# Shorter project-phase tail, a deeper attention software pipeline, and a reordered start of the mix phase

A Trainium2 kernel in raw Bass, reviewed for correctness before it was run.

## The reference

~~~python
import numpy as np
import jax
import jax.numpy as jnp
def _softmax(x, axis=-1):
    return jax.nn.softmax(x, axis=axis)
def _gelu(x):
    return jax.nn.gelu(x, approximate=True)
def _silu(x):
    return jax.nn.silu(x)
def _sigmoid(x):
    return jax.nn.sigmoid(x)
def _layernorm(x, axis=-1, eps=1e-05):
    m = jnp.mean(x, axis=axis, keepdims=True)
    v = jnp.var(x, axis=axis, keepdims=True)
    return (x - m) / jnp.sqrt(v + eps)
def _scatter_add(tgt, idx, src, axis=0):
    return tgt.at[idx].add(src)
def _segment_sum(src, seg, n):
    return jax.ops.segment_sum(src, seg, n)
kernel_name = 'mk_adaln_d1_jaxref_r4_b22d1f'
def setup_inputs(seed: int=0):
    np.random.seed(seed)
    _w = jnp.asarray
    def _L0_attn_setup():
        import jax, jax.numpy as jnp
        import numpy as np
        IGNORE = -100000.0
        key = jax.random.key(seed)
        ks = jax.random.split(key, 5)
        b, s, d_model = (4, 512, 512)
        n_q, n_kv, d_head = (32, 8, 64)
        std = 0.02
        return {'normalized_resid_pre': jax.random.normal(ks[0], (b, s, d_model), jnp.float32), 'W_Q': jax.random.normal(ks[1], (n_q, d_model, d_head), jnp.float32) * std, 'W_K': jax.random.normal(ks[2], (n_kv, d_model, d_head), jnp.float32) * std, 'W_V': jax.random.normal(ks[3], (n_kv, d_model, d_head), jnp.float32) * std, 'W_O': jax.random.normal(ks[4], (n_kv, d_head, d_model), jnp.float32) * std}
    _L0_attn_in = _L0_attn_setup()
    def _L0_ffn_setup():
        import jax, jax.numpy as jnp
        import numpy as np
        B, S, H, E, D, K = (2, 512, 512, 8, 512, 2)
        key = jax.random.key(seed)
        ks = jax.random.split(key, 4)
        return {'x': jax.random.normal(ks[0], (B, S, H), jnp.float32), 'router_w': jax.random.normal(ks[1], (H, E), jnp.float32) / np.sqrt(H).astype(np.float32), 'router_b': jnp.zeros((E,), jnp.float32), 'expert_w': jax.random.normal(ks[2], (E, H, D), jnp.float32) / np.sqrt(H).astype(np.float32), 'expert_b': jnp.zeros((E, D), jnp.float32), 'out_w': jax.random.normal(ks[3], (D, D), jnp.float32) / np.sqrt(D).astype(np.float32), 'out_b': jnp.zeros((D,), jnp.float32)}
    _L0_ffn_in = _L0_ffn_setup()
    _L0_c = _w((lambda *s: np.random.randn(*s).astype(np.float32) * 0.05)(1, 512))
    _L0_wmod = _w((lambda *s: np.random.randn(*s).astype(np.float32) * 0.05)(512, 6 * 512) * 512 ** (-0.5))
    _d = {'L0_attn_normalized_resid_pre': _L0_attn_in['normalized_resid_pre'], 'L0_attn_W_Q': _L0_attn_in['W_Q'], 'L0_attn_W_K': _L0_attn_in['W_K'], 'L0_attn_W_V': _L0_attn_in['W_V'], 'L0_attn_W_O': _L0_attn_in['W_O'], 'L0_ffn_router_w': _L0_ffn_in['router_w'], 'L0_ffn_router_b': _L0_ffn_in['router_b'], 'L0_ffn_expert_w': _L0_ffn_in['expert_w'], 'L0_ffn_expert_b': _L0_ffn_in['expert_b'], 'L0_ffn_out_w': _L0_ffn_in['out_w'], 'L0_ffn_out_b': _L0_ffn_in['out_b'], 'L0_c': _L0_c, 'L0_wmod': _L0_wmod}
    _x0 = _d['L0_attn_normalized_resid_pre']
    _d['L0_attn_normalized_resid_pre'] = jax.random.normal(jax.random.fold_in(jax.random.key(seed), 1), (1, 4096, 512), dtype=_x0.dtype)
    del _x0
    return _d
def reference(L0_attn_normalized_resid_pre, L0_attn_W_Q, L0_attn_W_K, L0_attn_W_V, L0_attn_W_O, L0_ffn_router_w, L0_ffn_router_b, L0_ffn_expert_w, L0_ffn_expert_b, L0_ffn_out_w, L0_ffn_out_b, L0_c, L0_wmod):
    def _L0_attn_ref(normalized_resid_pre, W_Q, W_K, W_V, W_O):
        import jax, jax.numpy as jnp
        import numpy as np
        IGNORE = -100000.0
        x = normalized_resid_pre
        b, s, _ = x.shape
        n_kv, d_head = (W_K.shape[0], W_K.shape[2])
        n_q = W_Q.shape[0]
        g = n_q // n_kv
        q = jnp.einsum('bpd,hdk->bphk', x, W_Q)
        k = jnp.einsum('bpd,ndk->bpnk', x, W_K)
        v = jnp.einsum('bpd,ndk->bpnk', x, W_V)
        gq = q.reshape(b, s, n_kv, g, d_head).transpose(0, 1, 3, 2, 4)
        scores = jnp.einsum('bqgnh,bknh->bnqk', gq, k) / jnp.sqrt(jnp.float32(d_head))
        causal = jnp.triu(jnp.ones((s, s), dtype=bool), k=1)
        scores = jnp.where(causal, IGNORE, scores)
        pattern = jax.nn.softmax(scores, axis=-1)
        z = jnp.einsum('bknh,bnqk->bqnh', v, pattern)
        attn_out = jnp.einsum('bqnh,nhd->bqd', z, W_O)
        return attn_out
    def _L0_ffn_ref(x, router_w, router_b, expert_w, expert_b, out_w, out_b):
        import jax, jax.numpy as jnp
        import numpy as np
        B, S, H, E, D, K = (2, 512, 512, 8, 512, 2)
        num_experts = expert_w.shape[0]
        router_logits = jnp.einsum('bsh,he->bse', x, router_w) + router_b
        router_probs = jax.nn.softmax(router_logits, axis=-1)
        top_k_probs, top_k_indices = jax.lax.top_k(router_probs, K)
        top_k_probs = top_k_probs / jnp.sum(top_k_probs, axis=-1, keepdims=True)
        onehot = jax.nn.one_hot(top_k_indices, num_experts, dtype=x.dtype)
        gates = jnp.einsum('bsk,bske->bse', top_k_probs, onehot)
        expert_out = jax.nn.gelu(jnp.einsum('bsh,ehd->ebsd', x, expert_w) + expert_b[:, None, None, :])
        combined = jnp.einsum('bse,ebsd->bsd', gates, expert_out)
        return jnp.einsum('bsd,df->bsf', combined, out_w) + out_b
    x = L0_attn_normalized_resid_pre
    mod = (_silu(L0_c) @ L0_wmod).reshape(L0_c.shape[0], 6, 1, -1)
    sa, ca, ga, sb, cb, gb = (mod[:, 0], mod[:, 1], mod[:, 2], mod[:, 3], mod[:, 4], mod[:, 5])
    ga = (2 * (ga >= 0) - 1) * jnp.maximum(jnp.abs(ga), 0.25)
    gb = (2 * (gb >= 0) - 1) * jnp.maximum(jnp.abs(gb), 0.25)
    h = _layernorm(x, axis=-1) * (1 + ca) + sa
    x = x + ga * _L0_attn_ref(h, L0_attn_W_Q, L0_attn_W_K, L0_attn_W_V, L0_attn_W_O)
    h = _layernorm(x, axis=-1) * (1 + cb) + sb
    x = x + gb * _L0_ffn_ref(h, L0_ffn_router_w, L0_ffn_router_b, L0_ffn_expert_w, L0_ffn_expert_b, L0_ffn_out_w, L0_ffn_out_b)
    return x
_drawn_inputs = setup_inputs
def setup_inputs(seed=0):
    import zlib
    import numpy as np
    out = dict(_drawn_inputs(seed))
    spreads = {'L0_ffn_router_b': (0.0, 1.677),
     'L0_ffn_expert_b': (0.0, 2.0),
     'L0_ffn_out_b': (0.0, 1.078)}
    factors = {'L0_attn_W_Q': 8.0, 'L0_attn_W_K': 8.0, 'L0_attn_W_V': 8.0, 'L0_attn_W_O': 8.0}
    for name, (base, spread) in spreads.items():
        noise = np.random.default_rng([zlib.crc32(name.encode()), seed]).standard_normal(out[name].shape)
        drawn = base * np.exp(spread * noise) if base else spread * noise
        out[name] = jnp.asarray(drawn.astype(out[name].dtype))
    for name, factor in factors.items():
        out[name] = (out[name] * factor).astype(out[name].dtype)
    return out
~~~

## The kernel before

This version passed the check below.

Parts that the change does not touch are left out, as marked.

~~~python
import math
from contextlib import ExitStack
import concourse.bass as bass
from concourse import mybir
F32 = mybir.dt.float32
F32R = mybir.dt.float32r
BF16 = mybir.dt.bfloat16
I32 = mybir.dt.int32
U32 = mybir.dt.uint32
FP16 = mybir.dt.float16
ALU = mybir.AluOpType
ACT = mybir.ActivationFunctionType
AX = mybir.AxisListType
P = 128
S = 4096
D = 512
C = D // P
BLK = 512
NB = S // BLK
TPB = BLK // P
HEADS = 8
GROUP = 4
DH = 64
PAIRS = HEADS // 2
KT = S // P
E = 8
NTILE = -(-((2 * S - E) // P + E) // 4) * 4
EPS = 1e-5
VHI, VMID, VONE, VLO = 0, DH, 2 * DH, 2 * DH + 1
VW = 3 * DH + 2
NEG = -1e30
SCALE = 1.0 / math.sqrt(DH)
P_SHIFT = 4 * math.log(2.0) / SCALE
# ... lines 34 to 39 left out
def project_phase(nc, io, sh):
    with ExitStack() as ctx:
        def sb(name, shape, dt):
            return ctx.enter_context(nc.sbuf_tensor(name, shape, dt))
        def sem(name):
            return ctx.enter_context(nc.semaphore(name))
        RAW = 4
# ... lines 47 to 69 left out
        QR = 4
        qh = [sb(f"qh{i}", [P, BLK], F32R) for i in range(QR)]
        ql = [sb(f"ql{i}", [P, BLK], F32R) for i in range(QR)]
        VR = 2
        vt = [sb(f"vt{i}", [P, HEADS, VW], BF16) for i in range(VR)]
        vr = [sb(f"vr{i}", [P, HEADS, DH], F32) for i in range(VR)]
        tp = [ctx.enter_context(nc.psum_tensor(f"tp{i}", [P, 512], F32)) for i in range(2)]
        NACC = 6
        acc = [ctx.enter_context(nc.psum_tensor(f"acc{i}", [P, 512], F32)) for i in range(NACC)]
# ... lines 79 to 111 left out
        NQK = 2 * PAIRS
        NIT = NQK + TPB
        HALF = NIT // 2
        X1_AFTER = 5
        PIECES = ([("mod", 0), ("mod", 1), ("wk", 0)] + [("wq", c) for c in range(C)]
                  + [("wv", 0)] + [("mod", m) for m in range(2, 6)])
        AT = {p: n for n, p in enumerate(PIECES)}
# ... lines 119 to 123 left out
        def _(sp):
            sp.dma_start(craw[:, :], io.c).then_inc(c_in, 16)
            sp.dma_start(xb[0][:, :, :], io.x[0]).then_inc(x_in[0], 16)
            for n, (kind, i) in enumerate(PIECES):
                if n >= RAW:
                    sp.wait_ge(raw_free[n % RAW], n // RAW)
                src = {"mod": io.wmod, "wk": io.wk, "wv": io.wv, "wq": io.wq}[kind][i]
                sp.dma_start(raw[n % RAW][:, :, :], src).then_inc(raw_in[n % RAW], 16)
                if n == X1_AFTER:
                    sp.dma_start(xb[1][:, :, :], io.x[1]).then_inc(x_in[1], 16)
# ... lines 134 to 174 left out
        CONST = 9 + VR
        @block.scalar
        def _(act):
# ... lines 178 to 197 left out
            def high_parts(b, lo, hi):
                for n in range(lo, hi):
# ... lines 200 to 205 left out
                    else:
# ... lines 207 to 209 left out
                        act.activation(vt[k][:, :, VHI:VHI + DH],
                                       acc[n % NACC][:, :].rearrange("p (h d) -> p h d", h=HEADS),
                                       ACT.Copy).then_inc(hi_out, 1)
                        act.wait_ge(acc_read, NACC + b * NIT + n + 1)
                        act.activation(vt[k][:, :, VMID:VMID + DH], vr[k][:, :, :], ACT.Copy)\
# ... lines 215 to 218 left out
            def weights_high(w, kind):
                k, n = slot(kind)
                act.wait_ge(raw_in[k], n)
                act.activation(w[:, :, :], raw[k][:, :, :], ACT.Copy).then_inc(w_hi, 1)
            weights_high(wkh, "wk")
            for c in range(C):
                act.wait_ge(w_sum, c + 1)
                act.activation(wqh[:, c, :], wsum[2 + c % 2][:, :], ACT.Copy).then_inc(w_hi, 1)
            weights_high(wvh, "wv")
            def step(b, s, ahead):
# ... lines 229 to 241 left out
        def _(dve):
# ... lines 243 to 268 left out
            def low_parts(b, lo, hi):
                for n in range(lo, hi):
# ... lines 271 to 276 left out
                    else:
                        t = n - NQK
                        k = t % VR
                        dve.tensor_tensor(vr[k][:, :, :],
                                          acc[n % NACC][:, :].rearrange("p (h d) -> p h d",
                                                                        h=HEADS),
                                          vt[k][:, :, VHI:VHI + DH], ALU.subtract)\
                           .then_inc(acc_read, 1)
                        dve.wait_ge(v_mid, b * TPB + t + 1)
                        dve.tensor_tensor(vt[k][:, :, VLO:VLO + DH], vr[k][:, :, :],
                                          vt[k][:, :, VMID:VMID + DH], ALU.subtract)\
                           .then_inc(v_ready, 1)
            dve.wait_ge(c_exp, 1)
# ... lines 290 to 298 left out
            layer_norm(0, 0, 16)
            def mod_sections(ms, bank0, cols):
                for i, m in enumerate(ms):
                    dve.wait_ge(mod_mm, m + 1)
                    dve.tensor_copy(mrow[i][:, :], acc[bank0 + i][:, :]).then_inc(mod_row, 1)
                for i, (col, dst, add) in enumerate(cols):
                    dve.wait_ge(col_mm, col + 1)
                    dve.tensor_scalar_add(dst[:, :], acc[bank0 + len(ms) + i][:, ::P], add)\
                       .then_inc(col_done, 1)
            mod_sections([0, 1], 0, [(0, sa, 0.0), (1, ca1, 1.0)])
            low_h(0, 0)
            def weights_low(w, wh, kind, high_parts_made):
                k, n = slot(kind)
                dve.wait_ge(raw_in[k], n)
                dve.wait_ge(w_hi, high_parts_made)
                dve.tensor_tensor(w[:, :, :], raw[k][:, :, :], wh[:, :, :].bitcast(F32),
                                  ALU.subtract).then_inc(raw_free[k], 1)
            weights_low(wkl, wkh, "wk", 1)
            for c in range(C):
                k, n = slot("wq", c)
                dve.wait_ge(raw_in[k], n)
                g = raw[k][:, :, :].rearrange("p a (b g d) -> p (a b) g d", g=GROUP, d=DH)
                def out(t):
                    return t[:, :].rearrange("p (n d) -> p n d", d=DH)
# ... lines 323 to 330 left out
                dve.wait_ge(w_sum, c + 1)
                dve.wait_ge(w_hi, 2 + c)
                dve.tensor_tensor(wql[:, c, :], wsum[2 + c % 2][:, :],
                                  wqh[:, c, :].bitcast(F32), ALU.subtract).then_inc(w_lo, 1)
            weights_low(wvl, wvh, "wv", C + 2)
            def step(b, s, ahead, x_count):
                if ahead:
                    layer_norm(b + 1, 1 - s, x_count)
                low_parts(b, 0, HALF)
                if ahead:
                    low_h(b + 1, 1 - s)
                low_parts(b, HALF, NIT)
            with dve.Fori(0, NB // 2 - 1) as it:
                step(2 * it, 0, True, it * 16 + 16)
                step(2 * it + 1, 1, True, it * 16 + 32)
            step(NB - 2, 0, True, NB // 2 * 16)
            step(NB - 1, 1, False, 0)
            mod_sections([2, 3, 4, 5], 0, [])
            dve.wait_ge(mod_row, 6)
            dve.tensor_copy(sh.sb[:, :], mrow[1][:, :]).then_inc(g_chain, 1)
            dve.tensor_scalar_add(sh.cb1[:, :], mrow[2][:, :], 1.0).then_inc(g_chain, 1)
            n = 2
            for i, dst in ((0, sh.ga), (3, sh.gb)):
                g = mrow[i]
                dve.wait_ge(mod_row, 3 + i)
                dve.tensor_scalar(gneg[:, :], g[:, :], -1.0, None, ALU.mult).then_inc(g_chain, 1)
                dve.tensor_scalar(gsgn[:, :], g[:, :], 0.0, 2.0, ALU.is_ge, ALU.mult)\
                   .then_inc(g_chain, 1)
                dve.wait_ge(g_chain, n + 2)
                dve.tensor_tensor(gabs[:, :], g[:, :], gneg[:, :], ALU.max).then_inc(g_chain, 1)
                dve.wait_ge(g_chain, n + 3)
                dve.tensor_scalar(gneg[:, :], gabs[:, :], 0.25, None, ALU.max)\
                   .then_inc(g_chain, 1)
                dve.wait_ge(g_chain, n + 4)
                dve.scalar_tensor_tensor(dst[:, :], gsgn[:, :], -1.0, gneg[:, :], ALU.add,
                                         ALU.mult).then_inc(g_chain, 1)
                n += 5
                dve.wait_ge(g_chain, n)
        @block.tensor
        def _(pe):
            def mod_section(m, bank):
                k, n = slot("mod", m)
                pe.wait_ge(raw_in[k], n)
                for c in range(C):
                    last = pe.matmul(acc[bank][:, :], cwide[:, c, :], raw[k][:, c, :],
                                     start=(c == 0), stop=(c == C - 1))
                last.then_inc(mod_mm, 1)
                pe.wait_ge(mod_mm, m + 1)
                pe.sem_inc(raw_free[k], 1)
            def column(row, bank, row_count):
                pe.wait_ge(mod_row, row_count)
                for c in range(C):
                    last = pe.transpose(acc[bank][:, c * P:(c + 1) * P],
                                        mrow[row][:, c * P:(c + 1) * P], sh.identf[:, :])
                last.then_inc(col_mm, 1)
            def transposes(b):
# ... lines 387 to 396 left out
            def products(b, s, lo, hi):
                pe.wait_ge(h_low, 2 + (b + 1) * C)
                for n in range(lo, hi):
                    pe.wait_ge(acc_read, b * NIT + n + 1)
                    if n == PAIRS:
                        pe.wait_ge(w_lo, C)
                    if n == NQK:
                        wait_weights("wv")
                    if n < NQK:
                        wh, wl = (wkh, wkl) if n < PAIRS else (wqh, wql)
                        j = n % PAIRS * P
                        last = three_terms(pe, acc[n % NACC][:, :],
                                           lambda c: wh[:, c, j:j + P], lambda c: wl[:, c, j:j + P],
                                           lambda c: hh[s][:, c, :], lambda c: hl[s][:, c, :])
                    else:
                        j = (n - NQK) * P
                        last = three_terms(pe, acc[n % NACC][:, :],
                                           lambda c: hh[s][:, c, j:j + P],
                                           lambda c: hl[s][:, c, j:j + P],
# ... lines 416 to 424 left out
            for m in range(2):
                mod_section(m, m)
            for m in range(2):
                column(m, 2 + m, m + 1)
            transposes(0)
            pe.wait_ge(col_done, 2)
            wait_weights("wk")
            with pe.Fori(0, NB // 2 - 1) as it:
                for s in range(2):
                    step(2 * it + s, s, True)
            for s in range(2):
                step(NB - 2 + s, s, s == 0)
            pe.wait_ge(acc_read, NACC + NB * NIT)
            for m in range(2, 6):
                mod_section(m, m - 2)
LAG = 3
CAP = (1, 2, 3, 2)
NEXT = 2
TAIL = 2
LEAD = 6
POOL_EVERY = 4
def attention_schedule():
    steps, first, last = [], [], []
    for head in range(2):
        for j in range(NB):
            first.append(len(steps))
            tiles = list(range(TPB * (j + 1)))
            if j > 0:
                full, short = tiles[:-TPB + 1], tiles[-TPB + 1:]
                tiles = full[:-1] + short[:-TAIL] + full[-1:] + short[-TAIL:]
            steps += [(head * NB + j, head, j, kt, max(0, kt - TPB * j)) for kt in tiles]
            last.append(len(steps) - 1)
    def items(u):
        return ([("max", u, q, kb) for q in range(TPB) for kb in range(u % NB + 1)]
                + [("row", u)])
    units = len(first)
    todo = [(max(0, first[u] - LEAD), it) for u in range(NEXT, units) for it in items(u)]
    todo += [(len(steps) - 1, it) for u in range(units, units + NEXT) for it in items(u)]
    carried = [[] for _ in steps]
    for g in reversed(range(len(steps))):
        while todo and todo[-1][0] >= g and (len(carried[g]) < CAP[steps[g][4]] or g == 0):
            carried[g].insert(0, todo.pop()[1])
    return steps, first, last, [it for u in range(NEXT) for it in items(u)], carried
def attend_phase(nc, io, sh):
    STEPS, FIRST, LAST, AHEAD, CARRIED = attention_schedule()
    ORDER = AHEAD + [it for c in CARRIED for it in c]
    NG = len(STEPS)
    NU = len(FIRST)
    ST, SQ = 3, 3
    NI = -(-(len(ORDER) - len(AHEAD)) // SQ) * SQ
    LEFT = NI - (len(ORDER) - len(AHEAD))
    with ExitStack() as ctx:
        def sb(name, shape, dt):
            return ctx.enter_context(nc.sbuf_tensor(name, shape, dt))
        def sem(name):
            return ctx.enter_context(nc.semaphore(name))
# ... lines 481 to 483 left out
        PR = 6
# ... lines 485 to 493 left out
        st = [ctx.enter_context(nc.psum_tensor(f"st{i}", [P, BLK], F32)) for i in range(ST)]
        zp = ctx.enter_context(nc.psum_tensor("zp", [P, TPB, 256], F32))
        sq = [ctx.enter_context(nc.psum_tensor(f"sq{i}", [P, BLK], F32)) for i in range(SQ)]
# ... lines 497 to 515 left out
        LOADS = 7
        PARTS = ((0, slice(0, NEXT * BLK)), (0, slice(NEXT * BLK, S)), (1, slice(0, S)))
        ROW_FILLS = {NEXT: 1, NB: 2}
# ... lines 519 to 524 left out
        NPOOL = lows(NG - 1, True)
        NDVE = NG - NPOOL
# ... lines 527 to 557 left out
        def _(pool):
# ... lines 559 to 570 left out
            with pool.Fori(0, PAIRS) as pair:
# ... lines 572 to 586 left out
                for g in range(NG):
                    if by_pool(g):
                        pool.wait_ge(exp_done, ST + pair * NG + g + 1)
                        pool.tensor_tensor(plo[g % PR][:, :], p32[g % PR][:, :],
                                           phi[g % PR][:, :], ALU.subtract)\
# ... lines 592 to 596 left out
        def _(act):
# ... lines 598 to 600 left out
            with act.Fori(0, PAIRS) as pair:
                def copy_z(u, half):
                    act.wait_ge(pv_done, PR + pair * NG + LAST[u] - (0 if half else TAIL) + 1)
                    if half == 0:
                        act.wait_ge(z_ready, pair * NU + u + 1)
# ... lines 606 to 608 left out
                for g in range(NG):
                    w = width(g)
                    scores = st[g % ST][:, 0:w] if w > P else st[g % ST][:, P:2 * P]
                    act.wait_ge(st_done, pair * NG + g + 1)
                    act.wait_ge(pv_done, pair * NG + g + 1)
                    act.activation(phi[g % PR][:, 0:w], scores, ACT.Exp, scale=SCALE)
                    act.activation(p32[g % PR][:, 0:w], scores, ACT.Exp, scale=SCALE)\
                       .then_inc(exp_done, 1)
                    for half in range(2):
                        back = LAG - TAIL * (1 - half)
# ... lines 619 to 623 left out
        def _(dve):
# ... lines 625 to 649 left out
            def low_p(pair, g):
                w = width(g)
                if not by_pool(g):
                    dve.wait_ge(exp_done, ST + pair * NG + g + 1)
                    dve.tensor_tensor(plo[g % PR][:, 0:w], p32[g % PR][:, 0:w],
                                      phi[g % PR][:, 0:w], ALU.subtract).then_inc(plo_dve, 1)
            def inverse_sums(pair, u):
                dve.wait_ge(z_copied, 2 + 2 * (pair * NU + u) + 2)
# ... lines 658 to 684 left out
        def _(pe):
            pe.sem_inc(pv_done, PR)
            def item(pair, n):
# ... lines 688 to 690 left out
                if n == 0:
                    pe.wait_ge(early_in, LOADS * 16)
                elif it == ("max", NEXT, 0, 0) or it[0] == "max" and j == 0 and it[2:] == (0, 0):
                    pe.wait_ge(kqv_in[head % 2], (pair + 1 + head // 2) * (LOADS * 16))
                if it[0] == "max" and it[2:] == (0, 0) and u in ROW_FILLS:
                    pe.wait_ge(k1_fill, ROW_FILLS[u] + 1)
                    pe.wait_ge(q1_fill, ROW_FILLS[u])
                head %= 2
                pe.wait_ge(sq_read, pair * NI + n + 1)
                if it[0] == "max":
                    q, kb = it[2:]
                    w = BLK if kb < j else (q + 1) * P
                    wide = max(w, 2 * P)
                    last = pe.matmul(sq[n % SQ][:, 0:wide],
# ... lines 705 to 707 left out
                    if kb == j:
                        last = pe.matmul(sq[n % SQ][:, w - P:w], sh.identb[:, :],
                                         sh.mask_qk[:, :], start=False, stop=True)
                else:
                    pe.wait_ge(m4_done, pair * NU + u + 1)
                    for q in range(TPB):
# ... lines 714 to 716 left out
            def scores(g):
# ... lines 718 to 729 left out
                last.then_inc(st_done, 1)
            def p_v_waits(pair, g):
                if by_pool(g):
                    pe.wait_ge(plo_pool, pair * NPOOL + lows(g, True))
                else:
                    pe.wait_ge(plo_dve, pair * NDVE + lows(g, False))
            def p_v(pair, g):
                u, head, j, kt, q0 = STEPS[g]
                for q in range(q0, TPB):
                    c = (q - q0) * P
                    if g == FIRST[u] and q % 2 == 0:
                        pe.wait_ge(z_copied, 2 * (pair * NU + u) + q // 2 + 1)
                    pe.matmul(zp[:, q, 0:VW - 1], phi[g % PR][:, c:c + P],
                              v[head][:, kt, 0:VW - 1], start=(kt == 0 and q % 2 == 0),
                              stop=False, skip_group_check=True)
                    last = pe.matmul(zp[:, q, 0:VONE + 1], plo[g % PR][:, c:c + P],
                                     v[head][:, kt, 0:VONE + 1], start=False,
                                     stop=(g == LAST[u]), skip_group_check=True)
                last.then_inc(pv_done, 1)
            def iteration(pair, final):
                n = len(AHEAD)
                for g in range(NG):
                    u = STEPS[g][0]
                    if g == FIRST[u]:
                        pe.wait_ge(sq_read, SQ + pair * NI + ORDER.index(("row", u)) + 1)
                    if g >= LAG:
                        p_v_waits(pair, g - LAG)
                    else:
                        pe.wait_ge(exp_done, pair * NG + g + 1)
                    scores(g)
                    for m in range(n, n + len(CARRIED[g])):
                        if not (final and ORDER[m][1] >= NU):
                            item(pair, m)
                    n += len(CARRIED[g])
                    if g >= LAG:
                        p_v(pair, g - LAG)
                for g in range(NG - LAG, NG):
                    p_v_waits(pair, g)
                    p_v(pair, g)
                if LEFT and not final:
                    pe.sem_inc(sq_done, LEFT)
            for n in range(len(AHEAD)):
                item(0, n)
            pe.wait_ge(k1_fill, 1)
            pe.wait_ge(q1_first, 1)
            with pe.Fori(0, PAIRS - 1) as pair:
                iteration(pair, False)
            iteration(PAIRS - 1, True)
def mix_phase(nc, io, sh):
    with ExitStack() as ctx:
        def sb(name, shape, dt):
            return ctx.enter_context(nc.sbuf_tensor(name, shape, dt))
        def sem(name):
            return ctx.enter_context(nc.semaphore(name))
        def bank(name, shape=(P, 512)):
            return ctx.enter_context(nc.psum_tensor(name, list(shape), F32))
        raw = sb("mraw", [P, C, 512], F32)
        woh, wol = (sb(n, [P, C, D], F32R) for n in ("woh", "wol"))
        rw = sb("rw", [P, C, E], F32)
        rwh, rwl = (sb(n, [P, C, E], F32R) for n in ("rwh", "rwl"))
# ... lines 790 to 802 left out
        th = [bank(f"th{i}") for i in range(2)]
        acc = [bank(f"macc{i}") for i in range(2)]
        lgt = sb("lgt", [E, BLK], F32)
        lg = bank("lg")
        lt = bank("lt", (P, TPB, E))
        w_in = [sem(f"mw_in{i}") for i in range(3)]
        small_in = sem("small_in")
        z_in = sem("z_in")
        x_in = [sem(f"mx_in{i}") for i in range(2)]
        we_in = sem("we_in")
        w_scaled = sem("w_scaled")
        ow_scaled = sem("ow_scaled")
        ow_hi = sem("ow_hi")
        ow_lo = sem("ow_lo")
        w_hi = sem("mw_hi")
        w_lo = sem("mw_lo")
        obg_done = sem("obg_done")
        tz_done = sem("tz_done")
# ... lines 821 to 830 left out
        h_done = sem("h_done")
        x1o_done = sem("x1o_done")
        x1_sent = sem("x1_sent")
        th_done = sem("th_done")
        h_high = sem("h_high2")
        h_low = sem("h_low2")
        h_sent = sem("h_sent")
        lg_done = sem("lg_done")
        lg_read = sem("lg_read")
        lt_done = sem("lt_done")
        lt_seen = sem("lt_seen")
        lt_read = sem("lt_read")
        block = ctx.enter_context(nc.Block())
        @block.sync
        def _(sp):
            sp.dma_start(raw[:, :, :], io.wo).then_inc(w_in[0], 16)
            sp.dma_start(z[:, :, :], io.z_scr[0]).then_inc(z_in, 16)
            sp.dma_start(xt[0][:, :, :], io.x[0]).then_inc(x_in[0], 16)
            sp.dma_start(rw[:, :, :], io.rw).then_inc(w_in[2], 16)
            sp.dma_start(rb[:, :], io.rb).then_inc(small_in, 16)
            sp.dma_start(ob[:, :], io.ob.broadcast_to([P, D])).then_inc(small_in, 16)
            sp.dma_start(xt[1][:, :, :], io.x[1]).then_inc(x_in[1], 16)
            sp.wait_ge(tz_done, C)
            sp.dma_start(z[:, :, :], io.z_scr[1]).then_inc(z_in, 16)
            sp.wait_ge(w_lo, 1)
            sp.dma_start(raw[:, :, :], io.ow).then_inc(w_in[1], 16)
            sp.wait_ge(tz_done, 2 * C)
            sp.dma_start(z[:, :, :], io.z_scr[2]).then_inc(z_in, 16)
            def step(b, s, e, more_x, more_z):
                sp.wait_ge(h_done, b + 1)
                sp.dma_start(io.h_scr[bass.ds(b * BLK, BLK), :].rearrange("(t p) d -> p t d", p=P),
                             h[:, :, :]).then_inc(h_sent, 16)
                sp.wait_ge(x1o_done, b + 1)
                sp.dma_start(io.x1_scr[b], xt[s][:, :, :]).then_inc(x1_sent, 16)
                if more_z:
                    sp.wait_ge(tz_done, (b + 3) * C)
                    sp.dma_start(z[:, :, :], io.z_scr[b + 3]).then_inc(z_in, 16)
                if more_x:
                    sp.wait_ge(x1_sent, (b + 1) * 16)
                    sp.dma_start(xt[s][:, :, :], io.x[b + 2]).then_inc(x_in[s], 16)
# ... lines 871 to 881 left out
        def _(pool):
            pool.wait_ge(small_in, 32)
            pool.tensor_tensor(ob[:, :], ob[:, :], sh.gb[:, :], ALU.mult).then_inc(obg_done, 1)
            pool.wait_ge(obg_done, 1)
            def residual(b, s):
# ... lines 887 to 891 left out
            for c in range(C):
                last = pool.tensor_tensor(raw[:, c, :], raw[:, c, :], sh.gb[:, :], ALU.mult)
            last.then_inc(ow_scaled, 1)
            residual(0, 0)
            residual(1, 1)
            pool.wait_ge(ow_hi, 1)
            pool.tensor_tensor(sh.owl[:, :, :], raw[:, :, :], sh.owh[:, :, :].bitcast(F32),
                               ALU.subtract).then_inc(ow_lo, 1)
            with pool.Fori(1, NB // 2) as it:
                for s in range(2):
                    residual(2 * it + s, s)
        @block.scalar
        def _(act):
            act.sem_inc(h_sent, 16)
            act.sem_inc(lg_read, 1)
            act.sem_inc(lt_read, 1)
            for c in range(C):
                act.wait_ge(w_scaled, c + 1)
                act.activation(woh[:, c, :], raw[:, c, :], ACT.Copy).then_inc(w_hi, 1)
            def z_high_part(b, s, c):
                if c == 0 and not (isinstance(b, int) and b < 2):
                    act.wait_ge(acc_done, (b - 1) * TPB)
                act.wait_ge(tz_done, b * C + c + 1)
                act.activation(zh[s][:, c, :], tz[c % 2][:, :], ACT.Copy).then_inc(z_high, 1)
            def deviation(b):
                act.wait_ge(mv_done, b + 1)
                act.activation(sd[:, :], mv[:, :, 1], ACT.Sqrt, bias=sh.eps[:, 0:1])\
                   .then_inc(sd_done, 1)
            def h_high_part(b, c):
                if c == 0:
                    act.wait_ge(lg_done, b)
                act.wait_ge(th_done, b * C + c + 1)
                act.activation(hh[:, c, :], th[c % 2][:, :], ACT.Copy).then_inc(h_high, 1)
            def logits_by_token(b):
                act.wait_ge(lt_done, b + 1)
                act.activation(sh.logits[:, bass.ds(b * TPB, TPB), :], lt[:, :, :], ACT.Copy)\
                   .then_inc(lt_read, 1)
            def logits(b):
                act.wait_ge(lg_done, b + 1)
                act.activation(lgt[:, :], lg[0:E, :], ACT.Identity, bias=rb[:, 0:1])\
                   .then_inc(lg_read, 1)
            def step(b, s, z, h, r):
                if h:
                    deviation(b - 1)
                if z:
# ... lines 937 to 940 left out
                if h:
                    h_high_part(b - 1, 0)
                if z:
                    z_high_part(b + 1, 1 - s, 2)
                if h:
                    h_high_part(b - 1, 1)
                if z:
                    z_high_part(b + 1, 1 - s, 3)
                if h:
                    h_high_part(b - 1, 2)
                    h_high_part(b - 1, 3)
                if r:
                    logits_by_token(b - 2)
            for c in range(C):
                z_high_part(0, 0, c)
            act.wait_ge(w_in[2], 16)
            act.activation(rwh[:, :, :], rw[:, :, :], ACT.Copy).then_inc(w_hi, 1)
            act.wait_ge(small_in, 32)
            step(0, 0, True, False, False)
            step(1, 1, True, True, False)
            act.wait_ge(ow_scaled, 1)
            act.activation(sh.owh[:, :, :], raw[:, :, :], ACT.Copy).then_inc(ow_hi, 1)
            act.preload_act_table(ACT.Sqrt)
            with act.Fori(1, NB // 2 - 1) as it:
                for s in range(2):
                    step(2 * it + s, s, True, True, True)
            for s in range(2):
                step(NB - 2 + s, s, s == 0, True, True)
            step(NB, 0, False, True, True)
            logits(NB - 1)
            logits_by_token(NB - 1)
        @block.vector
        def _(dve):
            dve.sem_inc(z_low, 2)
            dve.sem_inc(x1_done, 2)
            dve.sem_inc(h_low, 2)
            def z_low_part(b, s, c):
                dve.wait_ge(z_high, b * C + c + 1)
                dve.tensor_tensor(zl[s][:, c, :], tz[c % 2][:, :], zh[s][:, c, :].bitcast(F32),
                                  ALU.subtract).then_inc(z_low, 1)
            def residual(b, s, t):
                dve.wait_ge(acc_done, b * TPB + t + 1)
                dve.tensor_tensor(xt[s][:, t, :], acc[t % 2][:, :], xt[s][:, t, :], ALU.add)\
                   .then_inc(x1_done, 1)
                dve.wait_ge(x1_done, 2 + b * TPB + t + 1)
                dve.bn_stats(bst[:, t, :], xt[s][:, t, :]).then_inc(bn_done, 1)
            def layer_norm(b, s):
# ... lines 988 to 993 left out
                for t in range(TPB):
                    dve.scalar_tensor_tensor(xhat[:, t, :], xt[s][:, t, :], mv[:, t, 0:1],
                                             sh.cb1[:, :], ALU.subtract, ALU.mult)\
                       .then_inc(xhat_done, 1)
                dve.wait_ge(sd_done, b + 1)
                dve.reciprocal(rstd[:, :], sd[:, :]).then_inc(rstd_done, 1)
                dve.wait_ge(rstd_done, b + 1)
                dve.wait_ge(xhat_done, b * TPB + TPB)
                if not isinstance(b, int) or b > 0:
                    dve.wait_ge(th_done, b * C)
                dve.wait_ge(h_sent, b * 16 + 16)
# ... lines 1005 to 1008 left out
            def h_low_part(b, c):
                dve.wait_ge(h_high, b * C + c + 1)
                dve.tensor_tensor(hl[:, c, :], th[c % 2][:, :], hh[:, c, :].bitcast(F32),
                                  ALU.subtract).then_inc(h_low, 1)
            def step(b, s, z, o, h, x_count):
                if h:
                    layer_norm(b - 1, 1 - s)
                if o:
                    dve.wait_ge(x_in[s], x_count)
                for t in range(TPB):
                    if z:
                        z_low_part(b + 1, 1 - s, t)
                    if o:
                        residual(b, s, t)
                    if h and t > 0:
                        h_low_part(b - 1, t - 1)
                if h:
                    h_low_part(b - 1, C - 1)
            dve.wait_ge(w_in[0], 16)
            for c in range(C):
                dve.tensor_tensor(raw[:, c, :], raw[:, c, :], sh.ga[:, :], ALU.mult)\
                   .then_inc(w_scaled, 1)
            dve.wait_ge(w_hi, C)
            dve.tensor_tensor(wol[:, :, :], raw[:, :, :], woh[:, :, :].bitcast(F32),
                              ALU.subtract).then_inc(w_lo, 1)
            for c in range(C):
                z_low_part(0, 0, c)
            dve.wait_ge(w_hi, C + 1)
            dve.tensor_tensor(rwl[:, :, :], rw[:, :, :], rwh[:, :, :].bitcast(F32),
                              ALU.subtract).then_inc(w_lo, 1)
            step(0, 0, True, True, False, 16)
            step(1, 1, True, True, True, 16)
            with dve.Fori(1, NB // 2 - 1) as it:
                for s in range(2):
                    step(2 * it + s, s, True, True, True, it * 16 + 16)
            for s in range(2):
                step(NB - 2 + s, s, s == 0, True, True, NB // 2 * 16)
            step(NB, 0, False, False, True, 0)
        @block.tensor
        def _(pe):
            def z_turn(b, c):
                if c == 0:
                    pe.wait_ge(z_in, b * 16 + 16)
                pe.wait_ge(z_low, b * C + c + 1)
                for t in range(TPB):
# ... lines 1054 to 1064 left out
            def attention_out(b, s, t):
# ... lines 1066 to 1068 left out
                tok = slice(t * P, (t + 1) * P)
                three_terms(pe, acc[t % 2][:, :], lambda c: zh[s][:, c, tok],
                            lambda c: zl[s][:, c, tok], lambda c: woh[:, c, :],
                            lambda c: wol[:, c, :]).then_inc(acc_done, 1)
            def logits_turn(b):
                pe.wait_ge(lg_read, b + 2)
# ... lines 1075 to 1085 left out
            def step(b, s, z, o, h, r):
                for t in range(TPB):
                    if z:
                        z_turn(b + 1, t)
                    if o:
                        attention_out(b, s, t)
                    if r and t == 0:
                        router(b - 2)
                    if h and t > 0:
                        h_turn(b - 1, t - 1)
                if r:
                    logits_turn(b - 2)
                if h:
                    h_turn(b - 1, C - 1)
            for c in range(C):
                z_turn(0, c)
            pe.wait_ge(w_lo, 1)
            step(0, 0, True, True, False, False)
            pe.wait_ge(w_lo, 2)
            step(1, 1, True, True, True, False)
            with pe.Fori(1, NB // 2 - 1) as it:
                for s in range(2):
                    step(2 * it + s, s, True, True, True, True)
            for s in range(2):
                step(NB - 2 + s, s, s == 0, True, True, True)
            step(NB, 0, False, False, True, True)
            router(NB - 1)
            logits_turn(NB - 1)
def experts_phase(nc, io, sh):
    N2 = 2 * KT
    with ExitStack() as ctx:
        def sb(name, shape, dt=F32):
            return ctx.enter_context(nc.sbuf_tensor(name, shape, dt))
        def sem(name):
            return ctx.enter_context(nc.semaphore(name))
# ... lines 1121 to 1132 left out
        PAD = KT // 2
        EPAD = E // 2
# ... lines 1135 to 1142 left out
        HOT = 4
# ... lines 1144 to 1147 left out
        gl = [sb(f"gl{i}", [P, D]) for i in range(R4)]
        ya = [sh.ga, sh.gb, sh.sb, sh.cb1]
        yb = [sb(f"yb{i}", [P, D]) for i in range(R4)]
        rhot = [y[:, :].rearrange("p (n r) -> p n r", r=P) for y in ya]
# ... lines 1152 to 1157 left out
        tps = [ctx.enter_context(nc.psum_tensor(f"tps{i}", [P, C, P], F32)) for i in range(2)]
        acc = [ctx.enter_context(nc.psum_tensor(f"eacc{i}", [P, 512], F32)) for i in range(R4)]
# ... lines 1160 to 1188 left out
        SEL_LINK = 17
# ... lines 1190 to 1306 left out
        def _(dve):
# ... lines 1308 to 1416 left out
            dve.wait_ge(ids_mm, R4 + N2 // HOT)
            dve.tensor_copy(ids[:, :], acc[3][:, 0:NTILE]).then_inc(ids_done, 1)
            def part(n, k):
                dve.wait_ge(high, n + 1)
                dve.tensor_tensor(hl[k % 2][:, :, :], tps[k % 2][:, :, :],
                                  hh[k % 2][:, :, :].bitcast(F32), ALU.subtract).then_inc(low, 1)
            def expert_step(n, it, k, ahead):
                if ahead:
# ... lines 1425 to 1517 left out
def adaln_block(nc, arrays, out):
    io, sh = Holder(), Holder()
    def scratch(name, shape, dt=F32):
        return nc.dram_tensor(name, shape, dt, kind="Internal").ap()
# ... lines 1522 to 1542 left out
    with ExitStack() as ctx:
        def sb(name, shape, dt):
            return ctx.enter_context(nc.sbuf_tensor(name, shape, dt))
# ... lines 1546 to 1555 left out
        with nc.sbuf_tensor("weraw", [P, E, C, D], F32) as sh.weraw:
            mix_phase(nc, io, sh)
        experts_phase(nc, io, sh)
def kernel(**inputs):
# ... lines 1560 to 1580 left out
    aps = {n: nc.dram_tensor(f"in_{n}", a.shape, mybir.dt.from_np(a.dtype),
                             kind="ExternalInput").ap() for n, a in laid.items()}
    out = nc.dram_tensor("out", [S, D], F32, kind="ExternalOutput").ap()
# ... lines 1584 to 1587 left out
~~~

## The change

The change trims idle time at three places. At the end of the projection, the modulation rows are consumed straight from their PSUM banks, without a copy to SBUF first, so each gate starts as soon as its own section is done. In attention, the P·V products trail the scores by four steps and three units of row maxima are prepared ahead; the scores now wait for their own PSUM slot. The mix phase fetches and splits the first z block before the output weights, and splits those weights chunk by chunk so that the scalar and vector engines overlap.

~~~diff
--- before.py
+++ after.py
@@ -344,16 +344,11 @@
                 step(2 * it, 0, True, it * 16 + 16)
                 step(2 * it + 1, 1, True, it * 16 + 32)
             step(NB - 2, 0, True, NB // 2 * 16)
             step(NB - 1, 1, False, 0)
-            mod_sections([2, 3, 4, 5], 0, [])
-            dve.wait_ge(mod_row, 6)
-            dve.tensor_copy(sh.sb[:, :], mrow[1][:, :]).then_inc(g_chain, 1)
-            dve.tensor_scalar_add(sh.cb1[:, :], mrow[2][:, :], 1.0).then_inc(g_chain, 1)
-            n = 2
-            for i, dst in ((0, sh.ga), (3, sh.gb)):
-                g = mrow[i]
-                dve.wait_ge(mod_row, 3 + i)
+            def residual_gate(section, dst, n):
+                g = acc[section - 2]
+                dve.wait_ge(mod_mm, section + 1)
                 dve.tensor_scalar(gneg[:, :], g[:, :], -1.0, None, ALU.mult).then_inc(g_chain, 1)
                 dve.tensor_scalar(gsgn[:, :], g[:, :], 0.0, 2.0, ALU.is_ge, ALU.mult)\
                    .then_inc(g_chain, 1)
                 dve.wait_ge(g_chain, n + 2)
@@ -363,10 +358,15 @@
                    .then_inc(g_chain, 1)
                 dve.wait_ge(g_chain, n + 4)
                 dve.scalar_tensor_tensor(dst[:, :], gsgn[:, :], -1.0, gneg[:, :], ALU.add,
                                          ALU.mult).then_inc(g_chain, 1)
-                n += 5
-                dve.wait_ge(g_chain, n)
+                dve.wait_ge(g_chain, n + 5)
+            residual_gate(2, sh.ga, 0)
+            dve.wait_ge(mod_mm, 4)
+            dve.tensor_copy(sh.sb[:, :], acc[1][:, :])
+            dve.wait_ge(mod_mm, 5)
+            dve.tensor_scalar_add(sh.cb1[:, :], acc[2][:, :], 1.0)
+            residual_gate(5, sh.gb, 5)
         @block.tensor
         def _(pe):
             def mod_section(m, bank):
                 k, n = slot("mod", m)
@@ -436,11 +436,11 @@
                 step(NB - 2 + s, s, s == 0)
             pe.wait_ge(acc_read, NACC + NB * NIT)
             for m in range(2, 6):
                 mod_section(m, m - 2)
-LAG = 3
+LAG = 4
 CAP = (1, 2, 3, 2)
-NEXT = 2
+NEXT = 3
 TAIL = 2
 LEAD = 6
 POOL_EVERY = 4
 def attention_schedule():
@@ -751,18 +751,16 @@
                 for g in range(NG):
                     u = STEPS[g][0]
                     if g == FIRST[u]:
                         pe.wait_ge(sq_read, SQ + pair * NI + ORDER.index(("row", u)) + 1)
-                    if g >= LAG:
-                        p_v_waits(pair, g - LAG)
-                    else:
-                        pe.wait_ge(exp_done, pair * NG + g + 1)
+                    pe.wait_ge(exp_done, pair * NG + g + 1)
                     scores(g)
                     for m in range(n, n + len(CARRIED[g])):
                         if not (final and ORDER[m][1] >= NU):
                             item(pair, m)
                     n += len(CARRIED[g])
                     if g >= LAG:
+                        p_v_waits(pair, g - LAG)
                         p_v(pair, g - LAG)
                 for g in range(NG - LAG, NG):
                     p_v_waits(pair, g)
                     p_v(pair, g)
@@ -842,18 +840,18 @@
         lt_read = sem("lt_read")
         block = ctx.enter_context(nc.Block())
         @block.sync
         def _(sp):
+            sp.dma_start(z[:, :, :], io.z_scr[0]).then_inc(z_in, 16)
             sp.dma_start(raw[:, :, :], io.wo).then_inc(w_in[0], 16)
-            sp.dma_start(z[:, :, :], io.z_scr[0]).then_inc(z_in, 16)
             sp.dma_start(xt[0][:, :, :], io.x[0]).then_inc(x_in[0], 16)
             sp.dma_start(rw[:, :, :], io.rw).then_inc(w_in[2], 16)
             sp.dma_start(rb[:, :], io.rb).then_inc(small_in, 16)
             sp.dma_start(ob[:, :], io.ob.broadcast_to([P, D])).then_inc(small_in, 16)
             sp.dma_start(xt[1][:, :, :], io.x[1]).then_inc(x_in[1], 16)
             sp.wait_ge(tz_done, C)
             sp.dma_start(z[:, :, :], io.z_scr[1]).then_inc(z_in, 16)
-            sp.wait_ge(w_lo, 1)
+            sp.wait_ge(w_lo, C)
             sp.dma_start(raw[:, :, :], io.ow).then_inc(w_in[1], 16)
             sp.wait_ge(tz_done, 2 * C)
             sp.dma_start(z[:, :, :], io.z_scr[2]).then_inc(z_in, 16)
             def step(b, s, e, more_x, more_z):
@@ -904,11 +902,8 @@
         def _(act):
             act.sem_inc(h_sent, 16)
             act.sem_inc(lg_read, 1)
             act.sem_inc(lt_read, 1)
-            for c in range(C):
-                act.wait_ge(w_scaled, c + 1)
-                act.activation(woh[:, c, :], raw[:, c, :], ACT.Copy).then_inc(w_hi, 1)
             def z_high_part(b, s, c):
                 if c == 0 and not (isinstance(b, int) and b < 2):
                     act.wait_ge(acc_done, (b - 1) * TPB)
                 act.wait_ge(tz_done, b * C + c + 1)
@@ -917,9 +912,9 @@
                 act.wait_ge(mv_done, b + 1)
                 act.activation(sd[:, :], mv[:, :, 1], ACT.Sqrt, bias=sh.eps[:, 0:1])\
                    .then_inc(sd_done, 1)
             def h_high_part(b, c):
-                if c == 0:
+                if c == 0 and not (isinstance(b, int) and b == 0):
                     act.wait_ge(lg_done, b)
                 act.wait_ge(th_done, b * C + c + 1)
                 act.activation(hh[:, c, :], th[c % 2][:, :], ACT.Copy).then_inc(h_high, 1)
             def logits_by_token(b):
@@ -952,8 +947,11 @@
                 if r:
                     logits_by_token(b - 2)
             for c in range(C):
                 z_high_part(0, 0, c)
+            for c in range(C):
+                act.wait_ge(w_scaled, c + 1)
+                act.activation(woh[:, c, :], raw[:, c, :], ACT.Copy).then_inc(w_hi, 1)
             act.wait_ge(w_in[2], 16)
             act.activation(rwh[:, :, :], rw[:, :, :], ACT.Copy).then_inc(w_hi, 1)
             act.wait_ge(small_in, 32)
             step(0, 0, True, False, False)
@@ -1023,17 +1021,18 @@
                     if h and t > 0:
                         h_low_part(b - 1, t - 1)
                 if h:
                     h_low_part(b - 1, C - 1)
+            for c in range(C):
+                z_low_part(0, 0, c)
             dve.wait_ge(w_in[0], 16)
             for c in range(C):
                 dve.tensor_tensor(raw[:, c, :], raw[:, c, :], sh.ga[:, :], ALU.mult)\
                    .then_inc(w_scaled, 1)
-            dve.wait_ge(w_hi, C)
-            dve.tensor_tensor(wol[:, :, :], raw[:, :, :], woh[:, :, :].bitcast(F32),
-                              ALU.subtract).then_inc(w_lo, 1)
             for c in range(C):
-                z_low_part(0, 0, c)
+                dve.wait_ge(w_hi, c + 1)
+                dve.tensor_tensor(wol[:, c, :], raw[:, c, :], woh[:, c, :].bitcast(F32),
+                                  ALU.subtract).then_inc(w_lo, 1)
             dve.wait_ge(w_hi, C + 1)
             dve.tensor_tensor(rwl[:, :, :], rw[:, :, :], rwh[:, :, :].bitcast(F32),
                               ALU.subtract).then_inc(w_lo, 1)
             step(0, 0, True, True, False, 16)
@@ -1098,11 +1097,11 @@
                 if h:
                     h_turn(b - 1, C - 1)
             for c in range(C):
                 z_turn(0, c)
-            pe.wait_ge(w_lo, 1)
+            pe.wait_ge(w_lo, C)
             step(0, 0, True, True, False, False)
-            pe.wait_ge(w_lo, 2)
+            pe.wait_ge(w_lo, C + 1)
             step(1, 1, True, True, True, False)
             with pe.Fori(1, NB // 2 - 1) as it:
                 for s in range(2):
                     step(2 * it + s, s, True, True, True, True)
~~~

## The check

The check is the build for the chip, then a run in the instruction-level simulator with its race detector on. The run must end, and the outputs must be finite and agree with the reference within bounds. The ways it can end:

A. it passes
B. a data race: two accesses to the same memory (SBUF, PSUM or DRAM) that nothing orders, a PSUM bank conflict among them
C. a semaphore race: a wait that different increments can meet, or an increment or clear that is not ordered with a wait and can change what the wait sees
D. deadlock or hang: instructions wait on each other for ever, whether the build finds the cycle, the simulator stops, or the run times out
E. NaN or inf turns up in an output or on the way
F. wrong values: finite, but they differ from the reference by more than the check allows
G. a read of memory that was never written or still holds another tile's data, or an access out of bounds
H. the build refuses the kernel: no space, an operand or instruction that the hardware rules do not allow, or a check of the builder such as low-precision accumulation
I. the chip stops the program with an error

## The review, before the run

**Project tail.** PE writes section m into `acc[m - 2]` after `pe.wait_ge(acc_read, NACC + NB * NIT)`, so no earlier reader of those banks remains.
- Sections 2, 3, 4 and 5 are ga, sb, cb and gb. The new code reads `acc[0]`, `acc[1]`, `acc[2]` and `acc[3]` behind `mod_mm` 3, 4, 5 and 6, which is the right mapping.
- Each `acc` is a full bank. DVE on bank 0 while PE fills bank 1 does not break the bank × quadrant rule in the Trainium skill's "PSUM — Partial Sum Buffer".
- `g_chain` gets five increments per gate. The waits are 2, 3, 4, 5 for `n = 0` and 7, 8, 9, 10 for `n = 5`. The two dropped increments match the old `n = 2` start.
- `gneg` is rewritten only after `gabs` was counted, and the second gate starts after 5.
- The `sh.sb` and `sh.cb1` writes carry no increment. A later DVE instruction on the same in-order engine is waited for at 10, and their readers are in a later phase.
- `mod_row` now stops at 2. The visible waits, in `column`, need 1 and 2.

**Attention, `LAG = 4`.**
- Score slot: `exp_done` starts at `ST`, so `wait_ge(exp_done, pair * NG + g + 1)` means exp(g−3) finished, which frees `st[g % 3]`. With `LAG` 4 the old wait on plo(g−4) would not cover this. The explicit wait is now unconditional.
- Probability slots: ACT at g needs p_v(g−6), because `pv_done` starts at 6. PE issues that at step g−2, so six slots suffice.
- `p_v_waits` now comes after the items but still directly before `p_v`.
- `copy_z`: half 0 runs at `LAST + 2` and needs p_v(LAST−2). Half 1 runs at `LAST + 4` and needs p_v(LAST). PE issues both in that same step, after its scores, so there is no cycle. The last two steps of a unit touch only q ≥ 2, the other `zp` bank.
- `z_copied` for the next unit is needed at `LAST + 5`, one step after half 1.

**Attention, `NEXT = 3`.**
- AHEAD has 5 + 9 + 13 = 27 items. The carried total stays 2·(144 + 8) = 304, so `NI = 306` and `LEFT = 2`, as before. Slots `n % SQ` stay aligned across pairs.
- Unit 3's 17 items plus 4 that spill back from later units make 21, due by step 18. Steps 0..18 have room for 27, so nothing is dumped on step 0.
- No step carries more than 3 items, equal to `SQ`, so an item's `sq_read` wait needs only reads of earlier steps.
- The next pair's 27 items start near step 265, long after head 0's last product (step 143 plus the lag).
- `PARTS`, `ROW_FILLS` and the `("max", NEXT, 0, 0)` wait all follow `NEXT`.

**Mix start.**
- `w_lo` is now 4 (wol chunks) + 1 (rwl). SP and PE wait for `C`, then PE waits for `C + 1`. No visible wait keeps the old count.
- wol chunk c waits `w_hi >= c + 1`. ACT reached that after `w_scaled >= c + 1`, so the DVE read of its own scaled `raw` is ordered by semaphore. The skill's "VectorE: DVE Perf Modes" says the engine's drain alone would not do that.
- The reload of `raw` waits for all four chunks, and ACT's reads precede them.
- PE z_turn, ACT z_high and DVE z_low circulate through two banks with `z_low` starting at 2. Both ACT and DVE finish this before the weights, so their orders agree.
- The dropped `lg_done` wait for block 0 was a wait for 0.

**Least trusted place.** The unseen DVE and Pool attention loops. If `inverse_sums` sat at a fixed offset from `LAST`, DVE could block on `z_copied` while PE waits for `sq_read` or `m4_done`. The visible ACT code derives its offset from `LAG`, so the same is likely there. Arithmetic and dtypes are unchanged.

Chances: A 0.83, B 0.05, C 0.02, D 0.05, E 0.01, F 0.02, G 0.01, H 0.01, I 0.00.

Forecast: A

## The result

The version passed the check.

## Which parts matter

Each of these was run through the same check:

- the change without its part at lines 348 to 368 (from `mod_sections([2, 3, 4, 5], 0, [])`) of the kernel before: passed the check
- the change without its part at lines 765 to 847 (from `p_v(pair, g - LAG)`) of the kernel before: failed with a data race ("RaceCondition: Single-core race (core 0) / READ(plo0) without proper synchronization with prior op WRITE(plo0) which is DVE instruction #337, but this READ is only synchronized with DVE instructions through #336. / Prior Instruction I-4968 : DVE TensorTensor wait:S[exp_done]>=R[DVE_tmp_4965] out=[dt.float16@plo0_set:[[512, 128], [1, 512]]] in=[dt.float32@p32_0_set:[[512, 128], [1, 512]], dt.float16@phi0_set:[[512, 128], [1, 512]]] op=AluOpType.subtract  update:S[plo_dve]++1")
- the change without its part at lines 1027 to 1104 (from `dve.wait_ge(w_in[0], 16)`) of the kernel before: deadlocked ("DeadlockException: Deadlock detected! / simulate(): machine quiescent with 46 timeline(s) still parked — deadlock: /   core 0 I-18469: parked on SemWait { wait: SyncWait { sync_type: semaphore, id: 180, ant_name: Some("tz_done"), wait_mode: sem_ge_imm, wait_value: Some(4), wait_reg: None }, receive_overhead_ns: 0 }")

## Why

The whole change passed the check. Three runs with a part left out show which parts depend on each other.

**Products and the low parts of P.** `p_v` reads `plo[g % PR]`, written by DVE or Pool. The only printed PE lines that count those writes are in `p_v_waits`: `pe.wait_ge(plo_pool, ...)` or `pe.wait_ge(plo_dve, ...)`. The change removes the call from in front of `scores(g)` and puts it directly before `p_v(pair, g - LAG)`.

The run without the second half decides. The race detector reported "READ(plo0) without proper synchronization with prior op WRITE(plo0)", with PE synchronised only one DVE instruction short. The wait left in its place in front of `scores(g)`, on `exp_done`, counts ACT's exponentials. It says nothing of DVE's subtraction that follows them. The part left out reaches line 847, the `z` load in the mix phase's sync block, but the reported buffer belongs to attention.

**Score slots.** Step g overwrites `st[g % 3]`, last read by exponential g−3. With `LAG = 3`, waiting for `plo` of step g−3 implied that exponential had finished. With `LAG = 4`, the same call would reach only g−4. `pe.wait_ge(exp_done, pair * NG + g + 1)`, with `exp_done` started at `ST`, covers g−3 exactly. Keeping the old conditional wait with the larger lag would leave the slot unprotected by that line; not run.

**Probability slots.** ACT at step g waits `pv_done` for product g−6, because PE starts that semaphore with `PR` = 6. PE issues that product at step g−2, so a lag of 4 fits six slots.

**Start of the mix phase.** The engines' orders must agree. `dve.sem_inc(z_low, 2)` lets PE run `z_turn(0, 0)` and `z_turn(0, 1)`. The third turn waits for `z_low` 3, which DVE's first `z_low_part` supplies. In the new version ACT and DVE both do all four z parts before the weights, so the chain drains.

The run without the part from `dve.wait_ge(w_in[0], 16)` deadlocked. In that variant:
- DVE stands at the old `dve.wait_ge(w_hi, C)`, which precedes its z loop.
- ACT's `woh` copies, which raise `w_hi`, now come after its z loop. ACT stands in that loop at c = 2, waiting for `tz_done` 3.
- PE stands at `z_turn(0, 2)`, waiting for `z_low` 3, which only DVE's z loop raises.

This is a closed cycle. The one printed park, `tz_done` at 4, fits `sp.wait_ge(tz_done, C)`, which is starved by it. The message prints no other timeline, so the cycle is counted from the code. The same part also holds the `w_lo` counts: the old DVE code raises `w_lo` only to 2, so `sp.wait_ge(w_lo, C)` could not have been met either, but SP reaches that wait only after the `tz_done` wait at which it stands.

**Weight counts.** `w_lo` now reaches 4 after the `wol` chunks and 5 after `rwl`. SP waits for `C` before it reloads `raw`. PE waits for `C`, then `C + 1`. An old value of 1 at SP would let the reload start after one chunk, when DVE may still have to read the rest; not run.

**Project tail.** The run that kept the old tail passed too, so the other parts do not need this one. The new form waits for `mod_mm` 3, 4, 5 and 6 before reading banks 0, 1, 2 and 3. `g_chain` is counted as 5 and then 5.

**Not settled.** No run isolates `LAG = 4`, `NEXT = 3` or the dropped `lg_done` wait for block 0, which was a wait for 0. Much of the DVE and Pool attention code is left out above.

## On a chip

The pass does not show that the reordering saves time on a chip; nothing shown measures it. The copies to `sh.sb` and `sh.cb1` now carry no increment, and the Trainium skill's "VectorE: DVE Perf Modes" says the engine's drain alone does not make a following read safe. The five counted instructions of the second gate, with their waits, follow the copies on the same engine; for readers on other engines a chip run also leans on the boundary between phases, whose code is not shown.

## The review in hindsight

The forecast was right. Two steps decided it, and the runs with a part left out bear on both.

The review said of `p_v_waits` that it "now comes after the items but still directly before `p_v`". Without that placement the run raced on `plo0`.

It also said of the mix start that "Both ACT and DVE finish this before the weights, so their orders agree". Restoring the old DVE order, together with the old `w_lo` counts on DVE and PE, broke that agreement and the run deadlocked.

The count "exp(g−3) finished, which frees `st[g % 3]`" explains why the `exp_done` wait had to become unconditional, though no run isolates it. The place it trusted least, the unseen DVE and Pool attention loops, gave no trouble in this run. No real flaw shows in the steps that can be checked against the printed code.

## What to carry to other kernels

When a wait is moved to shorten a stall, list every hazard it covered, directly or through another engine's wait, and find the line that covers each one now: here a wait on exponentials did not replace the wait on the low parts. When work is reordered on one engine of a ring with few slots, check that every other engine in that ring handles the same items in a compatible order. If one engine takes the weights first and another the activations first, they can block each other, as the run without the vector engine's reordering did.
